# A change to a kernel

A Trainium2 kernel in Tile for eight cores. Each change is traced through the code before it is run; then its result is given, and at the end why.

## The inputs

From the reference program:

~~~python
kernel_name = 'mk_prb_d1_jaxref_r4_faa65b'
~~~

The reference program's inputs, by name, type and shape, before any split over the cores:

~~~text
L0_attn_x: bfloat16 [16, 512, 256]
L0_attn_Wq: bfloat16 [512, 256]
L0_attn_Wkv_down: bfloat16 [64, 256]
L0_attn_Wk_up: bfloat16 [512, 64]
L0_attn_Wv_up: bfloat16 [512, 64]
L0_attn_Wo: bfloat16 [256, 512]
L0_ffn_w_gate: bfloat16 [704, 256]
L0_ffn_w_up: bfloat16 [704, 256]
L0_ffn_w_down: bfloat16 [256, 704]
~~~

## The kernel

This version passes the check below.

~~~python
import concourse.bass as bass
from concourse import mybir
from concourse.kernels.custom_comms.mesh import tile_mesh_allgather_device
from concourse.libnrt import PhysicalAddress, get_dma_mask_from_physical, logical_to_physical_core_id
F32 = mybir.dt.float32
F16 = mybir.dt.float16
BF = mybir.dt.bfloat16
I32 = mybir.dt.int32
U16 = mybir.dt.uint16
A = mybir.AluOpType
AF = mybir.ActivationFunctionType
X = mybir.AxisListType.X
ALL = ("core_a", "core_b", "hbm")
GROUPS = [list(range(8))]
NT = 8
NH = 16
LEAD = 4
MAGIC = 1.5 * 2.0**22
NORM_ON_ACT = range(0, NH, 2)
def input_shard_spec():
    return {
        "L0_attn_x": (ALL, None, None),
        "L0_ffn_w_gate": (("core_a", "core_b"), "hbm"),
        "L0_ffn_w_up": (("core_a", "core_b"), "hbm"),
        "L0_ffn_w_down": (ALL, None),
    }
def gather_on_rank0(tc, cc, recv, out, mine):
    for arm in tc.SwitchCoreId([mybir.EngineType.Pool]):
        me = arm.logical % 8
        phys = [logical_to_physical_core_id(arm.logical - me + r, arm.node_id_4, trn_type="TRN2") for r in range(8)]
        masks = [get_dma_mask_from_physical(p, phys[0]) for p in phys]
        to = PhysicalAddress.from_phys(phys[0])
        cc.remote_dma(out[:, me], mine, remote_sem=recv, pid=to.pnc, routing_id=to.rid, dma_engine_mask=masks[me])
        if me == 0:
            cc.wait_inc(recv, sum(m.bit_count() for m in masks), acquire=[out])
def v16(ap):
    return ap.rearrange("p (b j) -> p b j", j=16)
def ajb(ap):
    return ap.rearrange("p (a j b) -> p a j b", a=4, j=16)
def bc(ap):
    return ap.rearrange("p (a b) -> p a b", a=4)[:, :, None, :].to_broadcast([128, 4, 16, 11])
def fp4_grid(nc, pool, P, F, y, y3, out, scale_bc, tag):
    e = pool.tile([P, F], F32, name="e_" + tag, bufs=2 if tag == "x" else 1)
    nc.vector.tensor_scalar(e[:].bitcast(I32), y.bitcast(I32), 0x7F800000, None, A.bitwise_and)
    nc.vector.tensor_scalar(e[:], e[:], 1.0, MAGIC, A.max, A.mult)
    nc.gpsimd.tensor_tensor(y, y, e[:], A.add)
    nc.gpsimd.tensor_tensor(y, y, e[:], A.subtract)
    nc.gpsimd.tensor_tensor(out, y3, scale_bc, A.mult)
def kernel(tc, ins, outs):
    nc = tc.nc
    out = outs[0]
    x = ins["L0_attn_x"]
    with (
        tc.sbuf_pool(name="const", bufs=1) as cp,
        tc.sbuf_pool(name="work", bufs=2) as wp,
        tc.sbuf_pool(name="pexp", bufs=3) as ep,
        tc.psum_pool(name="psA", bufs=2) as pA,
        tc.psum_pool(name="psB", bufs=3) as pB,
        tc.psum_pool(name="psC", bufs=3) as pC,
        tc.manual_schedule(engines={mybir.EngineType.PE}),
    ):
        xb = cp.tile([128, NT, 256], BF, name="xb")
        xf = x[:, :, :].rearrange("b (t p) d -> p (b t) d", p=128)
        nc.sync.dma_start(out=xb[:, 0:2, :], in_=xf[:, 0:2, :])
        nc.scalar.dma_start(out=xb[:, 2:4, :], in_=xf[:, 2:4, :])
        wkv = cp.tile([64, 256], BF, name="wkv")
        nc.scalar.dma_start(out=wkv[:], in_=ins["L0_attn_Wkv_down"][:, :])
        wk = cp.tile([128, 4, 64], BF, name="wk")
        nc.scalar.dma_start(out=wk[:], in_=ins["L0_attn_Wk_up"][:, :].rearrange("(k p) m -> p k m", p=128))
        wq = cp.tile([128, 4, 256], BF, name="wq")
        nc.scalar.dma_start(out=wq[:], in_=ins["L0_attn_Wq"][:, :].rearrange("(k p) m -> p k m", p=128))
        for i in range(2, 4):
            nc.sync.dma_start(out=xb[:, 2 * i : 2 * i + 2, :], in_=xf[:, 2 * i : 2 * i + 2, :])
        wgu = cp.tile([88, 4, 128], BF, name="wgu")
        nc.sync.dma_start(out=wgu[:, 0:2, :], in_=ins["L0_ffn_w_gate"][:, :].rearrange("(h p) c -> p h c", p=88))
        nc.sync.dma_start(out=wgu[:, 2:4, :], in_=ins["L0_ffn_w_up"][:, :].rearrange("(h p) c -> p h c", p=88))
        wd = cp.tile([32, 704], BF, name="wd")
        nc.sync.dma_start(out=wd[:], in_=ins["L0_ffn_w_down"][:, :])
        wv = cp.tile([128, 4, 64], BF, name="wv")
        nc.sync.dma_start(out=wv[:], in_=ins["L0_attn_Wv_up"][:, :].rearrange("(k p) m -> p k m", p=128))
        wo = cp.tile([128, 2, 512], BF, name="wo")
        nc.sync.dma_start(out=wo[:], in_=ins["L0_attn_Wo"][:, :].rearrange("(k p) m -> p k m", p=128))
        warm = cp.tile([128, 512], BF, name="warm")
        nc.vector.memset(warm[:], 0.0)
        mhalf = cp.tile([128, 4], F32, name="mhalf")
        nc.vector.memset(mhalf[:], -0.5)
        idf = cp.tile([128, 128], F32, name="idf")
        nc.gpsimd.memset(idf[:], 0.0)
        nc.gpsimd.affine_select(
            out=idf[:], in_=idf[:], compare_op=A.not_equal, fill=1.0, base=0,
            pattern=[[-1, 128]], channel_multiplier=1,
        )
        idh = cp.tile([128, 128], F16, name="idh")
        nc.vector.tensor_copy(idh[:], idf[:])
        idb = cp.tile([128, 128], BF, name="idb")
        nc.vector.tensor_copy(idb[:], idf[:])
        LT = [cp.tile([128, 1024], F16, name=f"LT{i}") for i in range(2)]
        QA = [cp.tile([128, 8, 512], F16, name=f"QA{i}") for i in range(2)]
        LR = [slice(0, 64), slice(64, 128)]
        ZR = [slice(64, 128), slice(0, 64)]
        OR = [slice(64, 65), slice(0, 1)]
        for i in range(2):
            eng = (nc.vector, nc.gpsimd)[i]
            eng.memset(LT[i][ZR[i], :], 0.0)
            eng.memset(LT[i][OR[i], :], -1.0)
            for g in (0, 4):
                eng.memset(QA[i][ZR[i], g : g + 4, :], 0.0)
        Ln = cp.tile([128, NT, 65], F16, name="Ln")
        nc.gpsimd.memset(Ln[:, :, 64:65], 1.0)
        def warm_up(n):
            for _ in range(n):
                pwm = pB.tile([128, 512], F32, name="pwm", tag="B")
                nc.tensor.matmul(pwm[:], warm[:, 0:128], warm[:], start=True, stop=True)
        st = cp.tile([128, NT, 6], F32, name="st")
        mv = cp.tile([128, NT, 2], F32, name="mv")
        rstd = cp.tile([128, NT], F32, name="rstd")
        nmean = cp.tile([128, NT], F32, name="nmean")
        xn = cp.tile([128, NT, 256], F16, name="xn")
        xn32 = cp.tile([128, NT, 256], F32, name="xn32")
        xnT = cp.tile([128, 2, 1024], F16, name="xnT")
        def layernorm(hb):
            ts = range(4 * hb, 4 * hb + 4)
            sl = slice(4 * hb, 4 * hb + 4)
            for t in ts:
                nc.vector.bn_stats(st[:, t, :], xb[:, t, :])
                nc.vector.bn_aggr(mv[:, t, :], st[:, t, :])
            nc.vector.tensor_scalar(rstd[:, sl], mv[:, sl, 1], 1e-5, None, A.add)
            nc.gpsimd.tensor_tensor(rstd[:, sl], rstd[:, sl], mhalf[:], A.pow)
            nc.vector.scalar_tensor_tensor(nmean[:, sl], mv[:, sl, 0], -1.0, rstd[:, sl], A.mult, A.mult)
            for t in ts:
                nc.vector.tensor_scalar(xn[:, t, :], xb[:, t, :], mv[:, t, 0:1], rstd[:, t : t + 1], A.subtract, A.mult)
            for k in range(2):
                pt = pC.tile([128, 4, 128], F16, name="pt", tag="C")
                for t in ts:
                    nc.tensor.transpose(pt[:, t - 4 * hb, :], xn[:, t, k * 128 : k * 128 + 128], idh[:])
                nc.scalar.copy(xnT[:, k, hb * 512 : hb * 512 + 512], pt[:].rearrange("p a b -> p (a b)"))
        wkvT = cp.tile([128, 2, 128], F16, name="wkvT")
        Mw = cp.tile([128, 2, 4, 128], F16, name="Mw")
        def weights_qk():
            pw = pC.tile([128, 2, 64], BF, name="pw", tag="C")
            for k in range(2):
                nc.tensor.transpose(pw[:, k, :], wkv[:, k * 128 : k * 128 + 128], idb[0:64, 0:64])
            nc.scalar.copy(wkvT[:, :, 0:64], pw[:])
            nc.scalar.copy(wkvT[:, :, 64:128], pw[:])
            for par in range(2):
                pm = pA.tile([128, 2, 4, 64], F32, name="pm", tag="A")
                for mt in range(2):
                    for pr in range(4):
                        nc.tensor.matmul(
                            pm[:, mt, pr, :],
                            wq[64 * par : 64 * par + 64, pr, mt * 128 : mt * 128 + 128],
                            wk[64 * par : 64 * par + 64, pr, :],
                            start=True, stop=True,
                        )
                nc.scalar.mul(Mw[:, :, :, 64 * par : 64 * par + 64], pm[:], 0.125)
        def latents(b):
            tk = slice(b * 512, b * 512 + 512)
            pl = pA.tile([128, 512], F32, name="pl", tag="A")
            for k in range(2):
                nc.tensor.matmul(pl[:], wkvT[:, k, :], xnT[:, k, tk], start=(k == 0), stop=(k == 1))
            nc.vector.tensor_copy(LT[0][0:64, tk], pl[0:64, :])
            nc.scalar.copy(LT[1][64:128, tk], pl[64:128, :])
        def latents_n(b):
            pn = pA.tile([128, 4, 64], F32, name="pn", tag="A")
            for t in range(4):
                for k in range(2):
                    nc.tensor.matmul(
                        pn[:, t, :], xnT[:, k, (4 * b + t) * 128 : (4 * b + t + 1) * 128], wkvT[:, k, 0:64],
                        start=(k == 0), stop=(k == 1),
                    )
            nc.scalar.copy(Ln[:, 4 * b : 4 * b + 4, 0:64], pn[:])
        def queries(g):
            b, pr = divmod(g, 4)
            pq = pA.tile([128, 512], F32, name="pq", tag="A")
            for k in range(2):
                nc.tensor.matmul(
                    pq[:], Mw[:, k, pr, :], xnT[:, k, b * 512 : b * 512 + 512], start=(k == 0), stop=(k == 1)
                )
            nc.scalar.copy(QA[0][0:64, g, :], pq[0:64, :])
            nc.scalar.copy(QA[1][64:128, g, :], pq[64:128, :])
        def quant_w(w3, P, NB, tag):
            F = NB * 16
            am = wp.tile([P, NB], F32, name="am_" + tag)
            nc.vector.tensor_reduce(am[:], w3, X, A.max, apply_absolute_value=True)
            nc.vector.tensor_scalar(am[:], am[:], 1.0 / 6.0, 1e-12, A.mult, A.max)
            iv = wp.tile([P, NB], F32, name="iv_" + tag)
            nc.vector.reciprocal(iv[:], am[:])
            nc.vector.tensor_scalar(iv[:], iv[:], 1.0 - 2.0**-22, None, A.mult)
            y = wp.tile([P, F], F32, name="y_" + tag, bufs=1)
            nc.gpsimd.tensor_tensor(v16(y[:]), w3, iv[:, :, None].to_broadcast([P, NB, 16]), A.mult)
            return y, am
        wguq = cp.tile([88, 4, 128], F16, name="wguq")
        wdq = cp.tile([32, 704], F16, name="wdq")
        wsend = cp.tile([128, 544], F16, name="wsend")
        wall = cp.tile([128, 8, 544], F16, name="wall")
        def quant_weights():
            nc.gpsimd.memset(wsend[64:128, 512:544], 0.0)
            fl = "p a b -> p (a b)"
            y, am = quant_w(v16(wgu[:].rearrange(fl)), 88, 32, "gu")
            fp4_grid(
                nc, wp, 88, 512, y[:], v16(y[:]), v16(wguq[:].rearrange(fl)), am[:, :, None].to_broadcast([88, 32, 16]), "gu"
            )
            y, am = quant_w(v16(wd[:]), 32, 44, "d")
            fp4_grid(
                nc, wp, 32, 704, y[:], y[:].rearrange("p (a b j) -> p a b j", a=4, j=16),
                wdq[:].rearrange("p (a j b) -> p a b j", a=4, j=16),
                am[:].rearrange("p (a b) -> p a b", a=4)[:, :, :, None].to_broadcast([32, 4, 11, 16]), "d",
            )
        def send_weights():
            pg = pC.tile([128, 4, 88], F16, name="pg", tag="C")
            for i in range(4):
                nc.tensor.transpose(pg[:, i, :], wguq[:, i, :], idh[0:88, 0:88])
            nc.vector.tensor_copy(
                wsend[:, 0:352].rearrange("p (m j b) -> p m j b", m=2, j=16),
                pg[:].rearrange("p a b -> p (a b)").rearrange("p (m b j) -> p m j b", m=2, j=16),
            )
            pd = pC.tile([128, 6, 32], F16, name="pd", tag="C")
            for c in range(6):
                n = 128 if c < 5 else 64
                nc.tensor.transpose(pd[0:n, c, :], wdq[:, c * 128 : c * 128 + n], idh[0:32, 0:32])
            ds = wsend[:, 352:544].rearrange("p (c o) -> p c o", c=6)
            nc.vector.tensor_copy(ds[:, 0:5, :], pd[:, 0:5, :])
            nc.vector.tensor_copy(ds[0:64, 5, :], pd[0:64, 5, :])
            tile_mesh_allgather_device(tc, wall[:], wsend[:], "R p f -> S p R f", replica_groups=GROUPS)
        wak = wall[:].rearrange("p (a k) n -> p a k n", k=2)
        def w_up(m, k, hf):
            return wak[:, 2 * hf : 2 * hf + 2, k, 176 * m : 176 * m + 176]
        def w_down(c, n):
            return wall[0:n, :, 352 + 32 * c : 384 + 32 * c]
        woT = cp.tile([128, 4, 256], BF, name="woT")
        BT = cp.tile([128, 4, 256], F16, name="BT")
        def weights_vo(step):
            if step == 0:
                pwo = pC.tile([128, 4, 256], BF, name="pwo", tag="C")
                for dt_ in range(4):
                    for ot in range(2):
                        nc.tensor.transpose(
                            pwo[:, dt_, ot * 128 : ot * 128 + 128], wo[:, ot, dt_ * 128 : dt_ * 128 + 128], idb[:]
                        )
                nc.scalar.copy(woT[:], pwo[:])
                return
            half = step - 1
            pb = pC.tile([128, 2, 256], F32, name="pb", tag="C")
            for par in range(2):
                ps = slice(64 * par, 64 * par + 64)
                for i in range(2):
                    pr = 2 * half + i
                    nc.tensor.matmul(pb[ps, i, :], wv[ps, pr, :], woT[ps, pr, :], start=True, stop=True)
            nc.scalar.copy(BT[:, 2 * half : 2 * half + 2, :], pb[:])
        xq = cp.tile([128, NT, 256], F16, name="xq")
        xqT = cp.tile([128, 2, 1024], F16, name="xqT")
        def normal_x(t2):
            for t in (t2, t2 + 1):
                nc.scalar.activation(
                    xn32[:, t, :], xb[:, t, :], AF.Identity, bias=nmean[:, t : t + 1], scale=rstd[:, t : t + 1]
                )
        def quant_x(t2):
            fl = "p t (b j) -> p (t b) j"
            d3 = xn32[:, t2 : t2 + 2, :].rearrange(fl, j=16)
            am = wp.tile([128, 32], F32, name="am_x")
            nc.vector.tensor_reduce(am[:], d3, X, A.max, apply_absolute_value=True)
            nc.vector.tensor_scalar(am[:], am[:], 1.0 / 6.0, 1e-12, A.mult, A.max)
            iv = wp.tile([128, 32], F32, name="iv_x")
            nc.vector.reciprocal(iv[:], am[:])
            y = wp.tile([128, 512], F32, name="y_x")
            nc.gpsimd.tensor_tensor(v16(y[:]), d3, iv[:, :, None].to_broadcast([128, 32, 16]), A.mult)
            fp4_grid(
                nc, wp, 128, 512, y[:], v16(y[:]), xq[:, t2 : t2 + 2, :].rearrange(fl, j=16),
                am[:, :, None].to_broadcast([128, 32, 16]), "x",
            )
        def xq_transpose(t2):
            px = pC.tile([128, 2, 2, 128], F16, name="px", tag="C")
            for i in range(2):
                for k in range(2):
                    nc.tensor.transpose(px[:, k, i, :], xq[:, t2 + i, k * 128 : k * 128 + 128], idh[:])
            nc.scalar.copy(xqT[:, :, t2 * 128 : t2 * 128 + 256], px[:].rearrange("p k t c -> p k (t c)"))
        On = cp.tile([128, NT, 512], F16, name="On")
        OT = cp.tile([128, 4, 1024], F16, name="OT")
        mcs, PTs, pos_ = {}, {}, {}
        def head(h):
            g, par = divmod(h, 2)
            return g, par, g // 4, g % 4
        def s_max(h, qt):
            g, par, b, pr = head(h)
            if par == 0 and qt == 0:
                mcs[g] = wp.tile([128, 2, 4], F16, name="mc", bufs=3)
            ps = pB.tile([128, 512], F32, name="ps", tag="B")
            nc.tensor.matmul(
                ps[:], QA[par][:, g, qt:512:4], LT[par][:, b * 512 : b * 512 + 512],
                start=True, stop=True,
            )
            nc.vector.tensor_reduce(mcs[g][:, par, qt : qt + 1], ps[:], X, A.max)
            if qt == 3:
                nc.sync.dma_start(out=QA[par][OR[par], g, :], in_=mcs[g][:, par, :])
        def scores(h, kt):
            g, par, b, pr = head(h)
            if kt == 0:
                PTs[h] = ep.tile([128, 4, 512], F16, name="PT")
            sT = pA.tile([128, 512], F32, name="sT", tag="A")
            ks = slice((4 * b + kt) * 128, (4 * b + kt) * 128 + 128)
            nc.tensor.matmul(sT[:], LT[par][:, ks], QA[par][:, g, :], start=True, stop=True)
            nc.scalar.activation(PTs[h][:, kt, :], sT[:], AF.Exp)
        def av(h, qt):
            g, par, b, pr = head(h)
            if qt == 0:
                pos_[h] = pC.tile([128, 4, 65], F32, name="po", tag="C")
            for kt in range(4):
                nc.tensor.matmul(
                    pos_[h][:, qt, :], PTs[h][:, kt, qt * 128 : qt * 128 + 128], Ln[:, 4 * b + kt, :],
                    start=(kt == 0), stop=(kt == 3),
                )
            if qt == 3:
                po = pos_[h]
                rl = wp.tile([128, 4], F32, name="rl")
                nc.vector.reciprocal(rl[:], po[:, :, 64])
                hh = 2 * pr + par
                if h in NORM_ON_ACT:
                    for q in range(4):
                        nc.scalar.mul(On[:, 4 * b + q, hh * 64 : hh * 64 + 64], po[:, q, 0:64], rl[:, q : q + 1])
                else:
                    nc.vector.tensor_tensor(
                        On[:, 4 * b : 4 * b + 4, hh * 64 : hh * 64 + 64], po[:, :, 0:64],
                        rl[:, :, None].to_broadcast([128, 4, 64]), A.mult,
                    )
        def o_transpose(g):
            b, pr = divmod(g, 4)
            pot = pC.tile([128, 4, 128], F16, name="pot", tag="C")
            for qt in range(4):
                nc.tensor.transpose(pot[:, qt, :], On[:, 4 * b + qt, pr * 128 : pr * 128 + 128], idh[:])
            nc.scalar.copy(OT[:, pr, b * 512 : b * 512 + 512], pot[:].rearrange("p a b -> p (a b)"))
        def scores2(s, i):
            qh, h = s // 8, 8 + s % 8
            g, par, b, pr = head(h)
            if i == 0:
                PTs[NH + s] = ep.tile([128, 4, 256], F16, name="PT2")
            sT = pA.tile([128, 2, 256], F32, name="sT2", tag="A")
            for k in range(2):
                ks = slice((4 + 2 * i + k) * 128, (4 + 2 * i + k) * 128 + 128)
                nc.tensor.matmul(
                    sT[:, k, :], LT[par][:, ks], QA[par][:, g, 256 * qh : 256 * qh + 256], start=True, stop=True
                )
            nc.scalar.activation(PTs[NH + s][:, 2 * i : 2 * i + 2, :], sT[:], AF.Exp)
        def av2(s, i):
            qh, hh_ = s // 8, s % 8
            if i == 0:
                pos_[NH + s] = pC.tile([128, 2, 65], F32, name="po2", tag="C")
            po = pos_[NH + s]
            for kt in range(4):
                nc.tensor.matmul(
                    po[:, i, :], PTs[NH + s][:, kt, i * 128 : i * 128 + 128], Ln[:, 4 + kt, :],
                    start=(kt == 0), stop=(kt == 3),
                )
            if i == 1:
                rl = wp.tile([128, 2], F32, name="rl2")
                nc.vector.reciprocal(rl[:], po[:, :, 64])
                t0 = 4 + 2 * qh
                if s % 2 == 0:
                    for q in range(2):
                        nc.scalar.mul(On[:, t0 + q, hh_ * 64 : hh_ * 64 + 64], po[:, q, 0:64], rl[:, q : q + 1])
                else:
                    nc.vector.tensor_tensor(
                        On[:, t0 : t0 + 2, hh_ * 64 : hh_ * 64 + 64], po[:, :, 0:64],
                        rl[:, :, None].to_broadcast([128, 2, 64]), A.mult,
                    )
        def o_transpose2(pr, qh):
            t0 = 4 + 2 * qh
            pot = pC.tile([128, 2, 128], F16, name="pot2", tag="C")
            for q in range(2):
                nc.tensor.transpose(pot[:, q, :], On[:, t0 + q, pr * 128 : pr * 128 + 128], idh[:])
            nc.scalar.copy(OT[:, pr, t0 * 128 : t0 * 128 + 256], pot[:].rearrange("p a b -> p (a b)"))
        hh = cp.tile([128, NT, 704], F16, name="hh")
        mine = cp.tile([128, NT, 256], BF, name="mine")
        acc = cp.tile([128, 2, 256], F32, name="acc")
        hqs, hqTs = {}, {}
        def ffn_up(t, hf):
            pgu = []
            for m, pool, tag in ((0, pA, "A"), (1, pC, "C")):
                p2 = pool.tile([128, 2, 176], F32, name="p2" + tag, tag=tag)
                for k in range(2):
                    nc.tensor.matmul(
                        p2[:], xqT[:, k, t * 128 : t * 128 + 128], w_up(m, k, hf), start=(k == 0), stop=(k == 1)
                    )
                pgu.append(p2)
            sg = wp.tile([128, 2, 176], F32, name="sg", bufs=3)
            nc.scalar.activation(sg[:], pgu[0][:], AF.Silu)
            nc.vector.scalar_tensor_tensor(
                hh[:, t, 352 * hf : 352 * hf + 352].rearrange("p (a n) -> p a n", a=2),
                sg[:], 2.0**-7, pgu[1][:], A.mult, A.mult,
            )
        def ffn_quant(t):
            h = hh[:, t, :]
            hm = wp.tile([128, 44], F32, name="hm", bufs=3)
            nc.vector.tensor_reduce(hm[:], h.rearrange("p (a j b) -> p a b j", a=4, j=16), X, A.max, apply_absolute_value=True)
            nc.vector.tensor_scalar(hm[:], hm[:], 2.0**21 / 6.0, 1e-12 * 2.0**14, A.mult, A.max)
            hi = wp.tile([128, 44], F32, name="hi", bufs=3)
            nc.vector.reciprocal(hi[:], hm[:])
            hi16 = wp.tile([128, 44], F16, name="hi16", bufs=3)
            nc.vector.tensor_scalar(hi16[:], hi[:], 128.0, 60000.0, A.mult, A.min)
            yh = wp.tile([128, 704], F16, name="yh", bufs=3)
            nc.vector.tensor_tensor(ajb(yh[:]), ajb(h), bc(hi16[:]), A.mult)
            yu = yh[:].bitcast(U16)
            nc.vector.tensor_scalar(yu, yu, 255, None, A.add)
            nc.vector.tensor_scalar(yu, yu, 0xFE00, None, A.bitwise_and)
            hq = wp.tile([128, 704], BF, name="hq", bufs=3)
            nc.gpsimd.tensor_tensor(ajb(hq[:]), ajb(yh[:]), bc(hm[:]), A.mult)
            hqs[t] = hq
        def hq_transpose(t):
            hq = hqs.pop(t)
            pht = pC.tile([128, 6, 128], BF, name="pht", tag="C")
            for c in range(6):
                n = 128 if c < 5 else 64
                nc.tensor.transpose(pht[0:n, c, :], hq[:, c * 128 : c * 128 + n], idb[:])
            hqT = wp.tile([128, 6, 128], BF, name="hqT", bufs=3)
            nc.scalar.copy(hqT[:, 0:5, :], pht[:, 0:5, :])
            nc.scalar.copy(hqT[0:64, 5, :], pht[0:64, 5, :])
            hqTs[t] = hqT
        def ffn_down(t, prs):
            hqT = hqTs.pop(t)
            pf = pC.tile([128, 256], F32, name="pf", tag="C")
            nc.tensor.matmul(pf[:], idb[:], xb[:, t, :], start=True, stop=False)
            for pr in prs:
                nc.tensor.matmul(pf[:], OT[:, pr, t * 128 : t * 128 + 128], BT[:, pr, :], start=False, stop=False)
            pf3 = pf[:].rearrange("p (r o) -> p r o", r=8)
            for c in range(6):
                n = 128 if c < 5 else 64
                nc.tensor.matmul(pf3, hqT[0:n, c, :], w_down(c, n), start=False, stop=(c == 5))
            if len(prs) == 4:
                nc.scalar.copy(mine[:, t, :], pf[:])
            else:
                nc.scalar.copy(acc[:, t - 6, :], pf[:])
        def attn_out(t, prs):
            pf = pC.tile([128, 256], F32, name="pf2", tag="C")
            for pr in prs:
                nc.tensor.matmul(
                    pf[:], OT[:, pr, t * 128 : t * 128 + 128], BT[:, pr, :], start=(pr == prs[0]), stop=(pr == prs[-1])
                )
            nc.vector.tensor_tensor(mine[:, t, :], pf[:], acc[:, t - 6, :], A.add)
        of = out[:, :, :].rearrange("(r b) (t p) d -> p r b t d", r=8, p=128)
        CH = ((0, 2), (2, 2), (4, 2), (6, 1), (7, 1))
        evs = {t0: cp.tile([128, 8, n, 256], BF, name=f"every{t0}") for t0, n in CH}
        def clear_out():
            for e in evs.values():
                nc.gpsimd.memset(e[:].bitcast(F32), 0.0)
        def send_out(i):
            t0, n = CH[i]
            gather_on_rank0(tc, cc, cc.sems[i], evs[t0][:], mine[:, t0 : t0 + n, :])
            for t in range(n):
                nc.sync.dma_start(out=of[:, :, t0 // 4, t0 % 4 + t, :], in_=evs[t0][:, :, t, :])
        def slot(h, fill=()):
            fill = list(fill)
            for i in range(4):
                if h < 8:
                    scores(h, i)
                for hm in lead.get(h, []):
                    s_max(hm, i)
                if h >= 1:
                    av(h - 1, i)
                if i == 1 and h % 2 == 1 and h >= 3:
                    o_transpose((h - 3) // 2)
                if i < len(fill):
                    fill[i]()
            for f in fill[4:]:
                f()
        def hslot(s, fill=()):
            fill = list(fill)
            for i in range(2):
                if s < 16:
                    scores2(s, i)
                if s < 4:
                    s_max(14 + s // 2, 2 * (s % 2) + i)
                if s >= 1:
                    av2(s - 1, i)
                if s >= 3 and s % 2 == 1 and i == 0:
                    o_transpose2((s - 3) // 2 % 4, (s - 3) // 8)
                if i < len(fill):
                    fill[i]()
            for f in fill[2:]:
                f()
        warm_up(14)
        weights_qk()
        layernorm(0)
        latents(0)
        queries(0)
        for qt in range(4):
            s_max(0, qt)
        queries(1)
        for qt in range(4):
            s_max(1, qt)
        latents_n(0)
        quant_weights()
        queries(2)
        for qt in range(4):
            s_max(2, qt)
        layernorm(1)
        queries(3)
        for qt in range(4):
            s_max(3, qt)
        latents(1)
        latents_n(1)
        lead = {h: [h + 4] for h in range(8)}
        L = lambda f, *a: (lambda: f(*a))
        slot(0, [L(queries, 4), L(send_weights), L(normal_x, 0), L(quant_x, 0)])
        slot(1, [L(queries, 5), L(normal_x, 2), L(quant_x, 2)])
        slot(2, [L(queries, 6), L(weights_vo, 0)])
        slot(3, [L(weights_vo, 1), L(queries, 7), L(normal_x, 4), L(quant_x, 4), L(weights_vo, 2)])
        slot(4, [L(xq_transpose, 0), L(normal_x, 6), L(quant_x, 6)])
        slot(5, [L(xq_transpose, 2)])
        slot(6, [L(xq_transpose, 4)])
        slot(7, [L(xq_transpose, 6)])
        clear_out()
        for t in range(NT):
            for hf in range(2):
                ffn_up(t, hf)
            if t < 4:
                av(7, t)
            if t == 6:
                o_transpose(3)
            s_max(12 + t // 4, t % 4)
        ffn_quant(0)
        D = lambda t, n=4: L(ffn_down, t, range(n))
        T = lambda t: L(hq_transpose, t)
        Q = lambda t: L(ffn_quant, t)
        W = lambda i: L(send_out, i)
        with tc.collective(replica_groups=GROUPS, shared_outs=[e[:] for e in evs.values()], sems=len(CH)) as cc:
            hslot(0)
            hslot(1, [Q(1)])
            hslot(2, [T(0)])
            hslot(3, [Q(2), D(0)])
            hslot(4, [T(1)])
            hslot(5, [Q(3), D(1), W(0)])
            hslot(6, [Q(4), T(2)])
            hslot(7, [D(2)])
            hslot(8, [T(3), Q(5)])
            hslot(9, [T(4), D(3), Q(6), W(1)])
            hslot(10, [D(4), Q(7)])
            hslot(11, [T(5)])
            hslot(12, [D(5), T(6), W(2)])
            hslot(13, [D(6, 1)])
            hslot(14, [T(7)])
            hslot(15, [D(7, 2)])
            hslot(16)
            o_transpose2(3, 1)
            attn_out(6, range(1, 4))
            send_out(3)
            attn_out(7, range(2, 4))
            send_out(4)
~~~

## The check

Each version is built for the chip and then run in the instruction-level simulator with its race detector on. The run must end, and the outputs must be finite and agree with the reference within bounds. A version can fail by a data race, a semaphore race, a deadlock, NaN or inf, wrong values, a read of memory that it has not written, or a refusal by the build. The simulator fills memory that was never written with NaN and refuses most reads of bytes that still belong to an earlier tile. Tile gives a tile its slot at its first write; tiles of one tag take their slots in the order in which the code first writes them, while other ready work may be reordered; a deadlock over slots is found when the kernel is built.

## Change 1, to the kernel above

~~~diff
--- before.py
+++ after.py
@@ -14,7 +14,7 @@
 GROUPS = [list(range(8))]
 NT = 8
 NH = 16
-LEAD = 4
+LEAD = 3
 MAGIC = 1.5 * 2.0**22
 NORM_ON_ACT = range(0, NH, 2)
 def input_shard_spec():
@@ -121,6 +121,7 @@
         def layernorm(hb):
             ts = range(4 * hb, 4 * hb + 4)
             sl = slice(4 * hb, 4 * hb + 4)
+            sl = slice(4 * hb, 4 * hb + 4)
             for t in ts:
                 nc.vector.bn_stats(st[:, t, :], xb[:, t, :])
                 nc.vector.bn_aggr(mv[:, t, :], st[:, t, :])
@@ -129,6 +130,8 @@
             nc.vector.scalar_tensor_tensor(nmean[:, sl], mv[:, sl, 0], -1.0, rstd[:, sl], A.mult, A.mult)
             for t in ts:
                 nc.vector.tensor_scalar(xn[:, t, :], xb[:, t, :], mv[:, t, 0:1], rstd[:, t : t + 1], A.subtract, A.mult)
+        def xn_transpose(hb):
+            ts = range(4 * hb, 4 * hb + 4)
             for k in range(2):
                 pt = pC.tile([128, 4, 128], F16, name="pt", tag="C")
                 for t in ts:
@@ -171,7 +174,7 @@
             nc.scalar.copy(Ln[:, 4 * b : 4 * b + 4, 0:64], pn[:])
         def queries(g):
             b, pr = divmod(g, 4)
-            pq = pA.tile([128, 512], F32, name="pq", tag="A")
+            pq = pC.tile([128, 512], F32, name="pq", tag="C")
             for k in range(2):
                 nc.tensor.matmul(
                     pq[:], Mw[:, k, pr, :], xnT[:, k, b * 512 : b * 512 + 512], start=(k == 0), stop=(k == 1)
@@ -225,8 +228,8 @@
         wak = wall[:].rearrange("p (a k) n -> p a k n", k=2)
         def w_up(m, k, hf):
             return wak[:, 2 * hf : 2 * hf + 2, k, 176 * m : 176 * m + 176]
-        def w_down(c, n):
-            return wall[0:n, :, 352 + 32 * c : 384 + 32 * c]
+        def w_down(c):
+            return wall[:, :, 352 + 32 * c : 384 + 32 * c]
         woT = cp.tile([128, 4, 256], BF, name="woT")
         BT = cp.tile([128, 4, 256], F16, name="BT")
         def weights_vo(step):
@@ -333,7 +336,8 @@
             g, par, b, pr = head(h)
             if i == 0:
                 PTs[NH + s] = ep.tile([128, 4, 256], F16, name="PT2")
-            sT = pA.tile([128, 2, 256], F32, name="sT2", tag="A")
+            pool, tag = (pA, "A") if s < 6 or i == 0 else (pB, "B")
+            sT = pool.tile([128, 2, 256], F32, name="sT2", tag=tag)
             for k in range(2):
                 ks = slice((4 + 2 * i + k) * 128, (4 + 2 * i + k) * 128 + 128)
                 nc.tensor.matmul(
@@ -371,7 +375,10 @@
         hh = cp.tile([128, NT, 704], F16, name="hh")
         mine = cp.tile([128, NT, 256], BF, name="mine")
         acc = cp.tile([128, 2, 256], F32, name="acc")
-        hqs, hqTs = {}, {}
+        hqT_s = {}
+        hq_s = [cp.tile([128, 768], BF, name=f"hq{i}") for i in range(3)]
+        for i in range(3):
+            nc.gpsimd.memset(hq_s[i][:, 704:768], 0.0)
         def ffn_up(t, hf):
             pgu = []
             for m, pool, tag in ((0, pA, "A"), (1, pC, "C")):
@@ -401,29 +408,26 @@
             yu = yh[:].bitcast(U16)
             nc.vector.tensor_scalar(yu, yu, 255, None, A.add)
             nc.vector.tensor_scalar(yu, yu, 0xFE00, None, A.bitwise_and)
-            hq = wp.tile([128, 704], BF, name="hq", bufs=3)
-            nc.gpsimd.tensor_tensor(ajb(hq[:]), ajb(yh[:]), bc(hm[:]), A.mult)
-            hqs[t] = hq
+            nc.gpsimd.tensor_tensor(ajb(hq_s[t % 3][:, 0:704]), ajb(yh[:]), bc(hm[:]), A.mult)
         def hq_transpose(t):
-            hq = hqs.pop(t)
             pht = pC.tile([128, 6, 128], BF, name="pht", tag="C")
             for c in range(6):
-                n = 128 if c < 5 else 64
-                nc.tensor.transpose(pht[0:n, c, :], hq[:, c * 128 : c * 128 + n], idb[:])
-            hqT = wp.tile([128, 6, 128], BF, name="hqT", bufs=3)
-            nc.scalar.copy(hqT[:, 0:5, :], pht[:, 0:5, :])
-            nc.scalar.copy(hqT[0:64, 5, :], pht[0:64, 5, :])
-            hqTs[t] = hqT
+                nc.tensor.transpose(pht[:, c, :], hq_s[t % 3][:, c * 128 : c * 128 + 128], idb[:])
+            hqT = wp.tile([128, 6, 128], BF, name="hqT")
+            if t < 4:
+                nc.scalar.copy(hqT[:], pht[:])
+            else:
+                nc.vector.tensor_copy(hqT[:], pht[:])
+            hqT_s[t] = hqT
         def ffn_down(t, prs):
-            hqT = hqTs.pop(t)
+            hqT = hqT_s.pop(t)
             pf = pC.tile([128, 256], F32, name="pf", tag="C")
             nc.tensor.matmul(pf[:], idb[:], xb[:, t, :], start=True, stop=False)
             for pr in prs:
                 nc.tensor.matmul(pf[:], OT[:, pr, t * 128 : t * 128 + 128], BT[:, pr, :], start=False, stop=False)
             pf3 = pf[:].rearrange("p (r o) -> p r o", r=8)
             for c in range(6):
-                n = 128 if c < 5 else 64
-                nc.tensor.matmul(pf3, hqT[0:n, c, :], w_down(c, n), start=False, stop=(c == 5))
+                nc.tensor.matmul(pf3, hqT[:, c, :], w_down(c), start=False, stop=(c == 5))
             if len(prs) == 4:
                 nc.scalar.copy(mine[:, t, :], pf[:])
             else:
@@ -446,101 +450,93 @@
             gather_on_rank0(tc, cc, cc.sems[i], evs[t0][:], mine[:, t0 : t0 + n, :])
             for t in range(n):
                 nc.sync.dma_start(out=of[:, :, t0 // 4, t0 % 4 + t, :], in_=evs[t0][:, :, t, :])
-        def slot(h, fill=()):
-            fill = list(fill)
-            for i in range(4):
-                if h < 8:
-                    scores(h, i)
-                for hm in lead.get(h, []):
-                    s_max(hm, i)
-                if h >= 1:
-                    av(h - 1, i)
-                if i == 1 and h % 2 == 1 and h >= 3:
-                    o_transpose((h - 3) // 2)
-                if i < len(fill):
-                    fill[i]()
-            for f in fill[4:]:
-                f()
-        def hslot(s, fill=()):
-            fill = list(fill)
-            for i in range(2):
-                if s < 16:
-                    scores2(s, i)
-                if s < 4:
-                    s_max(14 + s // 2, 2 * (s % 2) + i)
-                if s >= 1:
-                    av2(s - 1, i)
-                if s >= 3 and s % 2 == 1 and i == 0:
-                    o_transpose2((s - 3) // 2 % 4, (s - 3) // 8)
-                if i < len(fill):
-                    fill[i]()
-            for f in fill[2:]:
-                f()
+        due, clock = [], [0]
+        def later(n, f, *a):
+            due.append((clock[0] + n, f, a))
+        def tick():
+            now = [d for d in due if d[0] <= clock[0]]
+            due[:] = [d for d in due if d[0] > clock[0]]
+            for _, f, a in now:
+                f(*a)
+            clock[0] += 1
+        def head_av(h, qt):
+            av(h, qt)
+            if qt == 3 and h % 2 == 1:
+                later(4, o_transpose, h // 2)
+        def unit_av(s, i):
+            av2(s, i)
+            if i == 1 and s % 2 == 1:
+                later(4 if s < 15 else 1, o_transpose2, s % 8 // 2, s // 8)
         warm_up(14)
         weights_qk()
         layernorm(0)
+        xn_transpose(0)
         latents(0)
         queries(0)
-        for qt in range(4):
-            s_max(0, qt)
+        maxes = [(h, qt) for h in range(NH) for qt in range(4)]
+        def next_max(n=1):
+            for _ in range(n):
+                if maxes:
+                    s_max(*maxes.pop(0))
+        next_max(4)
         queries(1)
-        for qt in range(4):
-            s_max(1, qt)
         latents_n(0)
-        quant_weights()
-        queries(2)
-        for qt in range(4):
-            s_max(2, qt)
+        next_max(4)
+        for n in range(LEAD - 2):
+            if n % 2 == 0:
+                queries(2 + n // 2)
+            next_max(4)
         layernorm(1)
-        queries(3)
-        for qt in range(4):
-            s_max(3, qt)
-        latents(1)
-        latents_n(1)
-        lead = {h: [h + 4] for h in range(8)}
-        L = lambda f, *a: (lambda: f(*a))
-        slot(0, [L(queries, 4), L(send_weights), L(normal_x, 0), L(quant_x, 0)])
-        slot(1, [L(queries, 5), L(normal_x, 2), L(quant_x, 2)])
-        slot(2, [L(queries, 6), L(weights_vo, 0)])
-        slot(3, [L(weights_vo, 1), L(queries, 7), L(normal_x, 4), L(quant_x, 4), L(weights_vo, 2)])
-        slot(4, [L(xq_transpose, 0), L(normal_x, 6), L(quant_x, 6)])
-        slot(5, [L(xq_transpose, 2)])
-        slot(6, [L(xq_transpose, 4)])
-        slot(7, [L(xq_transpose, 6)])
+        later(0, queries, 2 + (LEAD - 1) // 2)
+        if LEAD < 4:
+            later(7, queries, 3)
+        later(1, quant_weights)
+        later(5, xn_transpose, 1)
+        later(9, latents, 1)
+        later(10, latents_n, 1)
+        for n in range(4):
+            later(12 + 4 * n, queries, 4 + n)
+            later((10, 13, 17, 21)[n], normal_x, 2 * n)
+            later((10, 13, 17, 21)[n], quant_x, 2 * n)
+            later(20 + 4 * n, xq_transpose, 2 * n)
+        later(11, send_weights)
+        for n in range(3):
+            later((14, 18, 19)[n], weights_vo, n)
+        for h in range(8):
+            for i in range(4):
+                scores(h, i)
+                next_max()
+                if i == 3:
+                    for qt in range(4):
+                        later(2 + qt, head_av, h, qt)
+                tick()
         clear_out()
         for t in range(NT):
             for hf in range(2):
                 ffn_up(t, hf)
-            if t < 4:
-                av(7, t)
-            if t == 6:
-                o_transpose(3)
-            s_max(12 + t // 4, t % 4)
-        ffn_quant(0)
-        D = lambda t, n=4: L(ffn_down, t, range(n))
-        T = lambda t: L(hq_transpose, t)
-        Q = lambda t: L(ffn_quant, t)
-        W = lambda i: L(send_out, i)
+                if hf == 1:
+                    next_max()
+                tick()
+        base = clock[0]
         with tc.collective(replica_groups=GROUPS, shared_outs=[e[:] for e in evs.values()], sems=len(CH)) as cc:
-            hslot(0)
-            hslot(1, [Q(1)])
-            hslot(2, [T(0)])
-            hslot(3, [Q(2), D(0)])
-            hslot(4, [T(1)])
-            hslot(5, [Q(3), D(1), W(0)])
-            hslot(6, [Q(4), T(2)])
-            hslot(7, [D(2)])
-            hslot(8, [T(3), Q(5)])
-            hslot(9, [T(4), D(3), Q(6), W(1)])
-            hslot(10, [D(4), Q(7)])
-            hslot(11, [T(5)])
-            hslot(12, [D(5), T(6), W(2)])
-            hslot(13, [D(6, 1)])
-            hslot(14, [T(7)])
-            hslot(15, [D(7, 2)])
-            hslot(16)
-            o_transpose2(3, 1)
-            attn_out(6, range(1, 4))
-            send_out(3)
-            attn_out(7, range(2, 4))
-            send_out(4)
+            for t in range(NT):
+                q = max(0, 3 * t - 2)
+                later(q, ffn_quant, t)
+                later(q + 6, hq_transpose, t)
+                d = (9, 12, 15, 18, 23, 24, 27, 31)[t]
+                later(d, ffn_down, t, range((4, 4, 4, 4, 4, 4, 1, 2)[t]))
+                if t in (1, 3, 5):
+                    later(d + 1, send_out, t // 2)
+            for s in range(16):
+                for i in range(2):
+                    scores2(s, i)
+                    next_max(1 if s >= 4 else 2)
+                    if i == 1:
+                        for q in range(2):
+                            later(2 + q, unit_av, s, q)
+                    tick()
+            while due:
+                tick()
+            for t in (6, 7):
+                attn_out(t, range(1 if t == 6 else 2, 4))
+                send_out(t - 3)
~~~

### Trace

1. Hunks in order.
- `LEAD` 4→3, now really read.
- `sl` duplicated.
- `layernorm` split; the transposes become `xn_transpose(hb)`.
- `queries` moves from tag "A" to tag "C".
- `w_down(c)` reads all 128 rows.
- `scores2` puts `i == 1` in tag "B" from `s = 6`.
- `hq` becomes three fixed `hq_s` tiles of 768 columns, with a zeroed tail.
- `hqT` drops to the pool's 2 buffers; its copy is one instruction, on VectorE for `t >= 4`.
- `slot`/`hslot` give way to `later`/`tick`/`next_max`, which reorder nearly everything.

2. The clock. `tick` runs entries due at or before `clock[0]`, in insertion order, then increments. A `later(n, ...)` made inside a tick uses the unincremented clock. The head loop covers ticks 0–31 and the FFN loop 32–47, so `base = 48`.

3. Are maxima and queries in time with LEAD 3? Before the loop `queries(0)`, `queries(1)`, `queries(2)` run, and heads 0, 1, 2 get their maxima. `later(0, queries, 2 + (LEAD - 1) // 2)` is `queries(3)` at tick 0, and `later(7, queries, 3)` repeats it. The repeat writes the same values to `QA[0][0:64, 3]` and `QA[1][64:128, 3]`. The max rows are partition 64 and partition 0, outside those ranges. Head 6 takes its maxima at steps 12–15, after both. The repeat is only wasted work.

4. Head h has its maxima at steps 4(h-3) to 4(h-3)+3, and `scores(h, 0)` is at 4h: the row DMA precedes its reader in the code. Head 8 starts at step 20; `xn_transpose(1)` is at 5, `latents(1)` at 9, `queries(4)` at 12. Heads 10, 12, 14 need queries of ticks 16, 20, 24, and come later. Maxima taken: 12 + 32 + 8 = 52, so heads 0–12 are done at base. The last 12 go four per unit: head 13 in s=0, 14 in s=1, 15 in s=2. `scores2` first needs head 13 at s=5. All precede use.

5. PT slots. `head_av(h, qt)` falls at 4h+5 to 4h+8; `PT` of h+3 is first written at 4h+12. Three buffers cover it. For `PT2`, `unit_av(s, q)` falls at 2s+3 and 2s+4 relative to base; unit s+3 starts at 2s+6. Covered too.

6. Can tag "C" lock up? `po` of head 1 lives over ticks 9–12 while `pg`, `pd` (tick 11) and `pq` of `queries(4)` (tick 12, before `av(1,3)`) also take C. A strict rotation of three would put `pq` on the slot `po` holds, ahead of the matmul that finishes `po`. But slots come from a free pool, and `pg` and `pd` are freed by VectorE copies that do not depend on `po`. The two spare slots recycle. The earlier code held `po` of head 7 across six `p2C` tiles, which likewise needs a free pool. Two `po` tiles never remain unfinished on TensorE together: the next head starts one tick after the previous ends.

7. `hq_s` reuse. Relative to base, `ffn_quant` is at 0,1,4,7,10,13,16,19 and `hq_transpose` at 6,7,10,13,16,19,22,25. Slot 0: transpose 0 at 6, quant 3 at 7. Slot 1: transpose 1 at 7, quant 4 at 10. The last reuse is transpose 4 at 16, quant 7 at 19. Each read is written in the code before the overwrite, so Tile orders it as a WAR dependency.

8. `hqT` with 2 buffers, `ffn_down` at 9,12,15,18,23,24,27,31. Tile 2 (tick 10) follows down 0 (9); tile 3 (13) follows 12; tile 4 (16) follows 15; tile 5 (19) follows 18. Tile 6 at 22 finds tiles 4 and 5 both live, as down 4 is only at 23. Does this deadlock? The wait is on the VectorE copy, not on TensorE: the six transposes of tile 6 finish into `pht`, which stays in C.

9. TensorE then runs, in tick 22, `o_transpose2(3, 0)` and `unit_av(9, 1)`, then `scores2(11, 1)`, then `ffn_down(4)`. C holds `pht`, `po2` of unit 9 and `pot2`. `pot2` is emptied by `nc.scalar.copy(OT...)`, on ScalarE, needing nothing from the blocked copy. So `pf` gets a slot even if VectorE stood still. Down 4 reads `hqT` 4, long written, and `OT`, from ScalarE; `scores2(11, 1)` uses tag B, freed by ScalarE's exp. Down 4 then frees the buffer and the copy for tile 6 goes. Tile 7 (25) follows down 5 (24). This is a stall, no cycle.

10. Are `OT` columns ready? For the first half, `o_transpose2` lands at 2s+8: 10, 14, 18, 22, before downs 4 and 5 at 23 and 24. For the second half, pr 0 at 26 precedes down 6 at 27, which uses only pr 0; pr 1 at 30 precedes down 7 at 31. Pair 2 is at 34; pair 3, with delay 1, at 35, drained by `while due`. `attn_out` covers pairs 1–3 and 2–3, so each pair is added exactly once.

11. The padded contraction. `memset(hq_s[i][:, 704:768], 0.0)` is early and no quant write passes column 703. Chunk 5 transposes columns 640–767, so rows 64–127 of `pht[:, 5]` are zeros, and the whole `pht` is written before the full copy. The weight side, `wall` columns 512–543 on rows 64–127, comes from `memset(wsend[64:128, 512:544], 0.0)`, ahead of the gather. No NaN enters. `pht` is 1536 bytes, in one bank; VectorE may read bf16 in PSUM.

12. Weights and x. `quant_weights` is at 1, `send_weights` at 11, the first `w_up` in the FFN loop. `normal_x`/`quant_x` are at 10, 13, 17, 21, and `xq_transpose` at 20, 24, 28, 32; the last precedes `ffn_up(6, ...)`. `weights_vo` at 14, 18, 19 precedes any `BT` read. `o_transpose(3)` is at 36+4 = 40, before base.

13. Sends. `send_out(0)` at 13 follows downs 0 and 1 (9, 12); `send_out(1)` at 19 follows 15, 18; `send_out(2)` at 25 follows 23, 24. Semaphores and counts in `gather_on_rank0` are untouched. Rank 0's GpSimd wait needs only other cores' sends.

14. Space and banks. `hq_s` takes 4608 bytes in place of 4224 and `hqT` gives back 1536, so SBUF use falls. Pools stay at 2+3+3 banks; `pq` and `sT2` are one bank each.

15. Nothing found fails. The riskiest access is `hqT` tile 6 with both buffers live, closed by `pot2` being freed on ScalarE so that `ffn_down(4)` can run. The remaining doubt is the builder's handling of that stall. The forecast is a pass.

Verdict before the run: it passes the check (chance of passing: 88 in 100).

### Result

The version passed the check.

## Why change 1 passed

A near version read memory that it had not written, or went out of bounds:

~~~text
concourse.bass_interp.WorkerFailure: Worker process crashed during simulation: 1 (exit code 1), 2 (exit code 1), 3 (exit code 1), 4 (exit code 1), 6 (exit code 1), 7 (exit code 1), 8 (exit code 1)
Worker 1 raised RuntimeError: Attempt to read data for sbuf tensor OT_179 (id: 42) accessed memory that's uninitialized
(The other workers' errors are in this exception's `raised`, and on stderr.)
~~~

From that version to this one:

~~~diff
--- before.py
+++ after.py
@@ -524,5 +524,5 @@
                 later(q, ffn_quant, t)
                 later(q + 6, hq_transpose, t)
-                d = (9, 12, 15, 18, 22, 23, 26, 30)[t]
+                d = (9, 12, 15, 18, 23, 24, 27, 31)[t]
                 later(d, ffn_down, t, range((4, 4, 4, 4, 4, 4, 1, 2)[t]))
                 if t in (1, 3, 5):
~~~

The tightest spot is `ffn_down`, whose matmuls read `OT[:, pr, ...]`. `tick` runs equal-tick entries in insertion order, and every `ffn_down` is queued before the `for s in range(16)` loop, while each `o_transpose2` is queued later, inside `unit_av`. A shared tick would therefore put the reader first.

From `base`, `unit_av(s, 1)` runs at 2s+4, and `later(4 if s < 15 else 1, ...)` puts the transpose of an odd s up to 13 at 2s+8: 22 for s = 7, 26 for s = 9, 30 for s = 11. The line `d = (9, 12, 15, 18, 23, 24, 27, 31)[t]` sets tile 4 at 23, tile 6 at 27 and tile 7 at 31, each one tick after its last writer.

The near version had 22, 26 and 30 there, colliding with all three. Tile orders a read only after writes traced earlier; a write traced later is ordered behind the read, not ahead of it. The message names `OT` as uninitialized; likely the read is `ffn_down(4)` taking pair 3, written by `o_transpose2(3, 0)` later in tick 22. The deciding rule comes from the code's `tick`, with the simulator's check on unwritten memory.

On a chip. No chip run of this version is shown, and a pass in the simulator leaves that open.

The trace in hindsight. Step 10 decided it: it sets 22 before 23, 26 before 27 and 30 before 31, and with step 2's insertion order it closes the real risk. Step 15 puts the risk on `hqT` instead and never remarks that the `OT` margin is a single tick.

Step 13 is false in "Rank 0's GpSimd wait": `cc.wait_inc(recv, ...)` is called without blocking, so it executes nothing and holds no engine; later accesses to `out`, here the `evs` output DMAs, wait for the count. Its "only other cores' sends" is false too: `sum(m.bit_count() for m in masks)` runs over all eight senders, rank 0's own send among them.

Recounted and holding: 52 maxima before `base`, the `hq_s` ticks, the `hqT` ticks, 4608 against 4224 bytes. Steps 6 and 9 rested on free-pool slot allocation; the pass settles that neither tag "C" nor the two `hqT` buffers deadlock.

To carry over. When a kernel's order is rebuilt on a tick queue, compute writer and reader ticks for each shared buffer, and for equal ticks check which entry was queued first: a reader queued ahead of the first writer of its bytes reads unwritten bytes.
